# A change to a kernel

A Trainium2 kernel in Tile for eight cores. Each change is traced through the code before it is run; then its result is given, and at the end why.

## The reference

~~~python
import numpy as np
import jax
import jax.numpy as jnp
def _softmax(x, axis=-1):
    return jax.nn.softmax(x, axis=axis)
def _gelu(x):
    return jax.nn.gelu(x, approximate=True)
def _silu(x):
    return jax.nn.silu(x)
def _sigmoid(x):
    return jax.nn.sigmoid(x)
def _layernorm(x, axis=-1, eps=1e-05):
    m = jnp.mean(x, axis=axis, keepdims=True)
    v = jnp.var(x, axis=axis, keepdims=True)
    return (x - m) / jnp.sqrt(v + eps)
def _scatter_add(tgt, idx, src, axis=0):
    return tgt.at[idx].add(src)
def _segment_sum(src, seg, n):
    return jax.ops.segment_sum(src, seg, n)
kernel_name = 'mk_prb_d1_jaxref_r4_09bffb'
def setup_float32(seed: int=0):
    np.random.seed(seed)
    _w = jnp.asarray
    def _L0_attn_setup():
        import jax, jax.numpy as jnp
        import numpy as np
        import math
        N_EMBD = 512
        N_HEADS = 16
        HEAD_DIM = N_EMBD // N_HEADS
        CTX = 512
        def alibi_bias(seq_len: int, n_heads: int) -> jnp.ndarray:
            i = jnp.arange(seq_len)[:, None]
            j = jnp.arange(seq_len)[None, :]
            pos = jnp.where(j <= i, (j - i).astype(jnp.float32), 0.0)
            slopes = 2.0 ** (-8.0 / jnp.arange(1, n_heads + 1, dtype=jnp.float32))
            return slopes[:, None, None] * pos[None, :, :]
        def causal_mask(seq_len: int) -> jnp.ndarray:
            i = jnp.arange(seq_len)[:, None]
            j = jnp.arange(seq_len)[None, :]
            return jnp.where(j > i, -jnp.inf, 0.0).astype(jnp.float32)
        key = jax.random.key(0)
        k_x, k_qkv, k_o = jax.random.split(key, 3)
        scale = 1.0 / math.sqrt(N_EMBD)
        x = jax.random.normal(k_x, (2, CTX, N_EMBD), dtype=jnp.float32)
        W_qkv = jax.random.normal(k_qkv, (N_EMBD, 3 * N_EMBD), dtype=jnp.float32) * scale
        W_o = jax.random.normal(k_o, (N_EMBD, N_EMBD), dtype=jnp.float32) * scale
        return {'x': x, 'W_qkv': W_qkv, 'W_o': W_o}
    _L0_attn_in = _L0_attn_setup()
    def _L0_ffn_setup():
        import jax, jax.numpy as jnp
        import numpy as np
        B, S, H, E = (4, 512, 512, 8)
        key = jax.random.key(0)
        k_x, k_wg, k_w, k_b = jax.random.split(key, 4)
        x = jax.random.normal(k_x, (B, S, H), dtype=jnp.float32)
        wg = jax.random.normal(k_wg, (H, E), dtype=jnp.float32) * (1.0 / np.sqrt(H))
        W = jax.random.normal(k_w, (E, H, H), dtype=jnp.float32) * (1.0 / np.sqrt(H))
        b = jax.random.normal(k_b, (E, H), dtype=jnp.float32) * 0.01
        return {'x': x, 'wg': wg, 'W': W, 'b': b}
    _L0_ffn_in = _L0_ffn_setup()
    _d = {'L0_attn_x': _L0_attn_in['x'], 'L0_attn_W_qkv': _L0_attn_in['W_qkv'], 'L0_attn_W_o': _L0_attn_in['W_o'], 'L0_ffn_wg': _L0_ffn_in['wg'], 'L0_ffn_W': _L0_ffn_in['W'], 'L0_ffn_b': _L0_ffn_in['b']}
    _x0 = _d['L0_attn_x']
    _d['L0_attn_x'] = jax.random.normal(jax.random.fold_in(jax.random.key(0), 1), (2, 2048, 512), dtype=_x0.dtype)
    del _x0
    return _d
def reference_float32(L0_attn_x, L0_attn_W_qkv, L0_attn_W_o, L0_ffn_wg, L0_ffn_W, L0_ffn_b):
    def _L0_attn_ref(x, W_qkv, W_o):
        import jax, jax.numpy as jnp
        import numpy as np
        import math
        N_EMBD = 512
        N_HEADS = 16
        HEAD_DIM = N_EMBD // N_HEADS
        CTX = 512
        def alibi_bias(seq_len: int, n_heads: int) -> jnp.ndarray:
            i = jnp.arange(seq_len)[:, None]
            j = jnp.arange(seq_len)[None, :]
            pos = jnp.where(j <= i, (j - i).astype(jnp.float32), 0.0)
            slopes = 2.0 ** (-8.0 / jnp.arange(1, n_heads + 1, dtype=jnp.float32))
            return slopes[:, None, None] * pos[None, :, :]
        def causal_mask(seq_len: int) -> jnp.ndarray:
            i = jnp.arange(seq_len)[:, None]
            j = jnp.arange(seq_len)[None, :]
            return jnp.where(j > i, -jnp.inf, 0.0).astype(jnp.float32)
        bsz, seq_len, n_embd = x.shape
        qkv = jnp.einsum('bsd,de->bse', x, W_qkv)
        q, k, v = jnp.split(qkv, 3, axis=-1)
        def to_heads(t):
            return t.reshape(bsz, seq_len, N_HEADS, HEAD_DIM).transpose(0, 2, 1, 3)
        q, k, v = (to_heads(q), to_heads(k), to_heads(v))
        attn = jnp.einsum('bhqd,bhkd->bhqk', q, k) / math.sqrt(HEAD_DIM)
        attn = attn + alibi_bias(seq_len, N_HEADS)[None] + causal_mask(seq_len)[None, None]
        attn = jax.nn.softmax(attn, axis=-1)
        y = jnp.einsum('bhqk,bhkd->bhqd', attn, v)
        y = y.transpose(0, 2, 1, 3).reshape(bsz, seq_len, n_embd)
        return jnp.einsum('bsd,de->bse', y, W_o)
    def _L0_ffn_ref(x, wg, W, b):
        import jax, jax.numpy as jnp
        import numpy as np
        B, S, H, E = (4, 512, 512, 8)
        Bv, Sv, Hv = x.shape
        Ev = W.shape[0]
        xt = x.reshape(-1, Hv)
        logits = xt @ wg
        probs = jax.nn.softmax(logits, axis=-1)
        idx = jnp.argmax(probs, axis=-1)
        gate = jnp.take_along_axis(probs, idx[:, None], axis=1)
        onehot = jax.nn.one_hot(idx, Ev, dtype=x.dtype)
        expert_out = jnp.einsum('nh,eoh->neo', xt, W) + b[None, :, :]
        combine = onehot * gate
        out = jnp.einsum('ne,neo->no', combine, expert_out)
        return out.reshape(Bv, Sv, Hv)
    x = L0_attn_x
    xn = _layernorm(x, axis=-1)
    x = x + _L0_attn_ref(xn, L0_attn_W_qkv, L0_attn_W_o) + _L0_ffn_ref(xn, L0_ffn_wg, L0_ffn_W, L0_ffn_b)
    return x
_drawn_inputs = setup_float32
def setup_float32(seed=0):
    import zlib
    import numpy as np
    out = dict(_drawn_inputs(seed))
    spreads = {}
    factors = {'L0_ffn_b': 8.0}
    for name, (base, spread) in spreads.items():
        noise = np.random.default_rng([zlib.crc32(name.encode()), seed]).standard_normal(out[name].shape)
        drawn = base * np.exp(spread * noise) if base else spread * noise
        out[name] = jnp.asarray(drawn.astype(out[name].dtype))
    for name, factor in factors.items():
        out[name] = (out[name] * factor).astype(out[name].dtype)
    return out
def setup_inputs():
    return {k: jnp.asarray(v).astype(jnp.bfloat16) for k, v in setup_float32(0).items()}
def reference(**inputs):
    out = reference_float32(**{k: v.astype(jnp.float32) for k, v in inputs.items()})
    return jax.tree.map(lambda v: v.astype(jnp.bfloat16), out)
~~~

## The kernel

This version passes the check below.

~~~python
import math
import ml_dtypes
import numpy as np
import concourse.bass as bass
import concourse.tile as tile
from concourse import mybir
dt = mybir.dt
BF, F32 = dt.bfloat16, dt.float32
AF = mybir.ActivationFunctionType
ALU = mybir.AluOpType
AX = mybir.AxisListType
G8 = [list(range(8))]
NR = 28
def input_shard_spec():
    return {"L0_ffn_W": (("core_a", "core_b", "hbm"), None, None)}
def _bf(a):
    return np.asarray(a, np.float32).astype(ml_dtypes.bfloat16)
def _pieces(v):
    out, r = [], np.float64(np.float32(v))
    for _ in range(3):
        p = np.float64(_bf(r).astype(np.float32))
        out.append(p)
        r = r - p
    return out
def _alibi_tables():
    t = np.zeros((4, 2, 2, NR, 2, 2048), np.float32)
    pos = np.arange(2048)
    blk, loc = (pos // 128) * 128, pos % 128
    for hc in range(4):
        for half in range(2):
            for z in range(2):
                h = 4 * hc + half + 2 * z
                slope = np.float32(2.0) ** np.float32(-8.0 / (h + 1))
                s = _pieces(slope)
                q, k = t[hc, half, z, :, 0], t[hc, half, z, :, 1]
                for r in range(3):
                    k[r], q[r] = blk, s[r]
                    k[3 + r], q[3 + r] = loc, s[r]
                    k[6 + r], q[6 + r] = s[r], -blk
                    k[9 + r], q[9 + r] = s[r], -loc
    for r in range(16):
        t[:, :, :, 12 + r, 0] = (pos % 128) // 8 < r
    return _bf(t)
def kernel(tc: tile.TileContext, ins: dict, outs: list) -> None:
    nc = tc.nc
    x, wqkv, wo = ins["L0_attn_x"], ins["L0_attn_W_qkv"], ins["L0_attn_W_o"]
    wg, we, eb = ins["L0_ffn_wg"], ins["L0_ffn_W"], ins["L0_ffn_b"]
    out = outs[0]
    P = 128
    tabs = nc.inline_tensor(_alibi_tables(), name="alibi_tabs")
    sc = 1.0 / math.sqrt(32.0)
    full0 = np.zeros((4, 2, P, 2, 512), np.float32)
    for i in range(2):
        for z in range(2):
            r0 = 64 * z + (32 if i == 0 else 0)
            full0[:, i, r0 : r0 + NR] = _alibi_tables().astype(np.float32)[:, i, z, :, :, 0:512]
    tabs0 = nc.inline_tensor(_bf(full0), name="alibi_tabs0")
    kd = np.zeros((P, 2, P), np.float32)
    for half in range(2):
        for z in (0, 64):
            for rr in range(16):
                kd[z + (44 if half == 0 else 12) + rr, half, 8 * rr : 8 * rr + 8] = -1e30
    kdd = nc.inline_tensor(_bf(kd), name="kstep")
    from contextlib import ExitStack
    with ExitStack() as st:
        cst = st.enter_context(tc.sbuf_pool(name="cst", bufs=1))
        big = st.enter_context(tc.sbuf_pool(name="big", bufs=3))
        wk = st.enter_context(tc.sbuf_pool(name="wk", bufs=4))
        sm = st.enter_context(tc.sbuf_pool(name="sm", bufs=4))
        pp = st.enter_context(tc.sbuf_pool(name="pp", bufs=6))
        ps_s = st.enter_context(tc.psum_pool(name="ps_s", bufs=2))
        ps_a = st.enter_context(tc.psum_pool(name="ps_a", bufs=2))
        ps_o = st.enter_context(tc.psum_pool(name="ps_o", bufs=2))
        pid = nc.sync.partition_id()
        pida = nc.scalar.partition_id()
        pidt = nc.tensor.partition_id()
        b4 = (pidt // 4) * 4
        xl = cst.tile([P, 4, 512], BF, name="xl", tag="xl")
        xlv = x[bass.ds(pid // 4, 1), 0:512, :].rearrange("b (i p) d -> p (b i) d", p=P)
        xo = cst.tile([P, 4, 512], BF, name="xo")
        wq = cst.tile([P, 4, 3, P], BF, name="wq")
        wv = wqkv[:, :].rearrange("(k p) (s c) -> p k s c", p=P, s=3)
        warm = sm.tile([P, 1], F32, name="warm", bufs=1)
        nc.vector.memset(warm[:], 0.0)
        nc.scalar.activation(warm[:], warm[:], AF.Exp)
        nc.sync.dma_start(out=xl[:, 0, :], in_=xlv[:, 0, :])
        nc.sync.dma_start(out=xl[:, 1, :], in_=xlv[:, 1, :])
        def load_own(eng, p, gs):
            xv = x[bass.ds(p // 4, 1), :, :].rearrange("b (g z j c) d -> j (b z) c g d", z=2, j=4, c=64)
            for z in range(2):
                eng.dma_start(
                    out=xo[64 * z : 64 * z + 64, gs, :],
                    in_=xv[bass.ds(p % 4, 1), z, :, gs, :].rearrange("a c g d -> (a c) g d"),
                )
        load_own(nc.scalar, pida, slice(0, 2))
        nc.sync.dma_start(out=xl[:, 2:4, :], in_=xlv[:, 2:4, :])
        tab = [[cst.tile([P, 2, n], BF, name=f"tab{i}{r}") for r, n in enumerate((512, 1536))] for i in range(2)]
        def load_tab0(i, eng, p):
            eng.dma_start(
                out=tab[i][0][:], in_=tabs0[bass.ds(p % 4, 1), i, :, :, :].rearrange("a r s n -> (a r) s n")
            )
        def load_tab1(i):
            for z in range(2):
                base = 64 * z + (32 if i % 2 == 0 else 0)
                nc.sync.dma_start(
                    out=tab[i][1][base : base + NR, :, :],
                    in_=tabs[bass.ds(pid % 4, 1), i, z, :, :, 512:2048].rearrange("a r s n -> (a r) s n"),
                )
        for s, eng, p in ((0, nc.scalar, pida), (1, nc.scalar, pida), (2, nc.sync, pid)):
            eng.dma_start(out=wq[:, :, s, :], in_=wv[:, :, s, bass.ds((p % 4) * P, P)])
        load_tab0(0, nc.sync, pid)
        load_tab0(1, nc.scalar, pida)
        ident = cst.tile([P, P], BF, name="ident")
        nhalf = cst.tile([P, 4], F32, name="nhalf")
        zx = cst.tile([P, 512], BF, name="zx")
        nc.gpsimd.memset(zx[:], 0.0)
        nc.gpsimd.memset(nhalf[:], -0.5)
        nc.gpsimd.memset(ident[:], 0.0)
        nc.gpsimd.affine_select(
            out=ident[:], in_=ident[:], compare_op=ALU.not_equal, fill=1.0,
            base=0, pattern=[[-1, P]], channel_multiplier=1,
        )
        msk = cst.tile([P, 4], F32, name="msk")
        nc.vector.memset(msk[:], 0.0)
        for h in range(2):
            for z in range(2):
                rows = slice(64 * z + 32 * h, 64 * z + 32 * h + 32)
                nc.vector.memset(msk[rows, h : h + 1], sc)
                nc.vector.memset(msk[rows, 2 + h : 3 + h], 1.0)
        for i in range(2):
            (nc.vector if i % 2 else nc.gpsimd).memset(tab[i][1][:].bitcast(dt.uint32), 0)
        cau = cst.tile([P, 2, P], BF, name="cau")
        for i, (keep, fill) in enumerate(((3.0e38, 0.0), (0.0, -1e30))):
            nc.gpsimd.memset(cau[:, i, :], keep)
            nc.gpsimd.affine_select(
                out=cau[:, i, :], in_=cau[:, i, :], compare_op=ALU.is_ge, fill=fill, base=0, pattern=[[1, P]],
                channel_multiplier=-1,
            )
        kst = cst.tile([P, 2, P], BF, name="kst")
        load_own(nc.sync, pid, slice(2, 4))
        for i in range(2):
            load_tab1(i)
        nc.sync.dma_start(out=kst[:], in_=kdd[:, :, :])
        wet = cst.tile([P, 4, 512], BF, name="wet", tag="xl")
        nc.sync.dma_start(out=wet[:], in_=we[0, :, :].rearrange("(t p) h -> p t h", p=P))
        wgt = cst.tile([P, 4, 8], BF, name="wgt")
        nc.sync.dma_start(out=wgt[:], in_=wg[:, :].rearrange("(k p) e -> p k e", p=P))
        ebt = cst.tile([P, 512], BF, name="ebt")
        wot = cst.tile([P, 4, 512], BF, name="wot")
        nc.sync.dma_start(out=wot[:], in_=wo[:, :].rearrange("(k p) o -> p k o", p=P))
        def keep_busy(n, w=512, wide=False):
            pw = ps_s.tile([P, 2, 512], F32, name="S")[:, 0, :] if wide else ps_o.tile([P, 512], F32, name="pw", tag="o")[:]
            for _ in range(n):
                nc.tensor.matmul(pw[:, 0:w], zx[:, 0:P], zx[:, 0:w], start=True, stop=True)
        def whole(task, *args):
            for _ in task(*args):
                pass
        def transpose4(src, dst, cp):
            pt = ps_o.tile([P, 4, P], BF, name="pt", tag="o")
            for k in range(4):
                nc.tensor.transpose(out=pt[:, k, :], in_=src[:, k * P : (k + 1) * P], identity=ident[:])
            cp(dst, pt[:])
        vcopy = lambda o, i: nc.vector.tensor_copy(o, i)
        scopy = lambda o, i: nc.scalar.copy(o, i)
        QT = [[cst.tile([P, 512], BF, name=f"q{g}{h}") for h in range(2)] for g in range(4)]
        KT = [[cst.tile([P, 512], BF, name=f"k{g}{h}") for h in range(2)] for g in range(4)]
        KD = [[cst.tile([P, 512], BF, name=f"kd{g}{h}") for h in range(2)] if g > 1 else None for g in range(4)]
        VT = [cst.tile([P, 4, 4, 33], BF, name=f"v{g}") for g in range(4)]
        xno = cst.tile([P, 4, 512], BF, name="xno")
        xoT = [cst.tile([P, 4, P], BF, name=f"xoT{g}") for g in range(4)]
        XL = [cst.tile([P, 4, 256], BF, name=f"XL{z}") for z in range(2)]
        XA = [None] + [big.tile([P, 8, 8, 64], BF, name=f"XA{g}", tag="b") for g in range(1, 4)]
        mv = cst.tile([P, 4, 2], F32, name="mv")
        rs = cst.tile([P, 4], F32, name="rs")
        mvl = cst.tile([P, 4, 2], F32, name="mvl")
        rsl = cst.tile([P, 4], F32, name="rsl")
        def stats(src, mv, rs, *tiles):
            n = max(tiles) + 1 - min(tiles)
            bs = sm.tile([P, 3, 6], F32, name="bs")
            for k, i in enumerate(tiles):
                nc.vector.bn_stats(out=bs[:, k, :], in_=src[:, i, :])
            for k, i in enumerate(tiles):
                nc.vector.bn_aggr(out=mv[:, i, :], in_=bs[:, k, :])
            i0 = min(tiles)
            ve = sm.tile([P, 4], F32, name="ve")
            nc.vector.tensor_scalar_add(ve[:, 0:n], mv[:, i0 : i0 + n, 1], 1e-5)
            nc.gpsimd.tensor_tensor(out=rs[:, i0 : i0 + n], in0=ve[:, 0:n], in1=nhalf[:, 0:n], op=ALU.pow)
        def apply(src, mv, rs, i, dst):
            nc.vector.tensor_scalar(
                out=dst, in0=src[:, i, :], scalar1=mv[:, i, 0:1], scalar2=rs[:, i : i + 1],
                op0=ALU.subtract, op1=ALU.mult,
            )
        def share_x(i):
            with tc.collective(replica_groups=G8, shared_outs=[XA[i][:]], sems=1, stream=f"s{i % 2}") as cc:
                (recv,) = cc.sems
                inc = cc.remote_dma_broadcast_einops(
                    XA[i][:], xoT[i][:].rearrange("p k (z c) -> p (k z) c", z=2), remote_sem=recv,
                    repeat="R p k c -> S p k R c",
                )
                cc.wait_inc(recv, inc, acquire=[XA[i][:]])
        def qk_in(g, k, z):
            if g == 0:
                return XL[z][:, k, :]
            if z is None:
                return XA[g][:, 2 * k : 2 * k + 2, bass.ds(b4, 4), :].rearrange("p z r c -> p z (r c)")
        def v_in(g, k, i):
            z, h = i // 2, i % 2
            if g == 0:
                return XL[z][:, k, h * P : (h + 1) * P]
            return XA[g][:, 2 * k + z, bass.ds(b4 + 2 * h, 2), :].rearrange("p r c -> p (r c)")
        def prep(g, s, z=None):
            lo, n = (0, 512) if z is None else (256 * z, 256)
            if s < 2:
                dst = (QT, KT)[s][g]
                ps = ps_o.tile([P, n], F32, name="pqk", tag="o")
                for k in range(4):
                    nc.tensor.matmul(ps[:], wq[:, k, s, :], qk_in(g, k, z), start=(k == 0), stop=(k == 3))
                for h in range(2):
                    nc.vector.scalar_tensor_tensor(
                        out=dst[h][:, lo : lo + n], in0=ps[:], scalar=msk[:, 2 * s + h : 2 * s + h + 1],
                        in1=tab[h][g > 0][:, s, lo + (g - 1) * 512 * (g > 0) : lo + (g - 1) * 512 * (g > 0) + n], op0=ALU.mult, op1=ALU.add,
                    )
                return
            if z == 1:
                ps = ps_s.tile([P, 2, 512], F32, name="S")[:, 0, 0:n].rearrange("p (i h d) -> p i h d", i=2, h=4)
            else:
                ps = ps_o.tile([P, n // P, 4, 32], F32, name="pv", tag="o")[:]
            for i in range(n // P):
                for k in range(4):
                    nc.tensor.matmul(
                        ps[:, i, :, :], v_in(g, k, lo // P + i), wq[:, k, 2, :], start=(k == 0), stop=(k == 3)
                    )
            (vcopy if (g, z) in ((0, 0), (1, None), (3, None)) else scopy)(VT[g][:, lo // P : (lo + n) // P, :, 0:32], ps)
        def key_steps(g):
            for h in range(2):
                nc.vector.tensor_tensor(
                    out=KD[g][h][:].rearrange("p (a c) -> p a c", c=P),
                    in0=KT[g][h][:].rearrange("p (a c) -> p a c", c=P),
                    in1=kst[:, h : h + 1, :].to_broadcast([P, 4, P]), op=ALU.add,
                )
        zer = cst.tile([P, 264], BF, name="zer")
        yT = [cst.tile([P, 2, 4, 2, 64], BF, name=f"yT{g}") for g in range(4)]
        LMAX = 2.0**60
        y7 = cst.tile([P, 8, 80], BF, name="y7")
        yr7 = cst.tile([P, 8, 144], BF, name="yr7")
        lim = cst.tile([P, 8, 8], F32, name="lim")
        okm = cst.tile([P, 8], F32, name="okm")
        nc.gpsimd.memset(y7[:, :, 73:80], 0.0)
        nc.gpsimd.memset(yr7[:, :, 0:64], 0.0)
        class Attn:
            def __init__(self, t):
                self.t, self.g, self.c0 = t, t // 2, (t % 2) * 256
                others = [(m, h) for m in range(t) for h in range(2)]
                self.units = others[0:2] + [(t, 0), (t, 1)] + others[2:]
                self.P = {}
                self.acc = None
            def qk(self, n):
                m, half = self.units[n]
                diag = m == self.t
                g, c0 = self.g, self.c0
                S = ps_s.tile([P, 2, 512], F32, name="S")
                for j in range(2):
                    kb = 2 * m + j
                    parts = [(KT, 0, 256, j * 256)]
                    tri = diag and g <= 1
                    if diag:
                        tb = KT if tri else KD
                        parts = [(tb, 0, P, 0), (KT, P, P, P)] if j == 0 else [(tb, P, P, 256)]
                    for tb, q0, n_, c in parts:
                        low = tri and c in (0, 256)
                        for hh in range(2):
                            z = slice(64 * hh, 64 * hh + 64)
                            nc.tensor.matmul(
                                S[:, hh, c : c + n_],
                                tb[kb // 4][half][z, (kb % 4) * P : (kb % 4 + 1) * P],
                                QT[g][half][z, c0 + q0 : c0 + q0 + n_],
                                start=True, stop=not low, skip_group_check=low,
                            )
                        for hh in range(2 if low else 0):
                            nc.tensor.matmul(
                                S[:, hh, c : c + n_], ident[:], cau[:, 1, :], start=False, stop=True,
                                skip_group_check=True,
                            )
                w = 384 if diag else 512
                Pt = pp.tile([P, 2, 512], BF, name="Pt")
                nc.scalar.activation(Pt[:, :, 0:w], S[:, :, 0:w], AF.Exp)
                self.P[n] = Pt
            def mask(self, n):
                if self.units[n][0] != self.t or self.g <= 1:
                    return
                dg = self.P[n][:].rearrange("p h (j c) -> p h j c", j=2)[:, :, :, 0:P]
                nc.vector.tensor_tensor(
                    out=dg, in0=dg, in1=cau[:, 0, :].unsqueeze(1).unsqueeze(1).to_broadcast([P, 2, 2, P]), op=ALU.min
                )
            def pv(self, n):
                m, half = self.units[n]
                diag = m == self.t
                if self.acc is None:
                    self.acc = ps_a.tile([P, 2, 4, 33], F32, name="acc")
                    nc.tensor.matmul(
                        self.acc[:], zer[:, 0:P], zer[:], start=True, stop=False, skip_group_check=True
                    )
                Pt = self.P.pop(n)
                for j in range(2):
                    kb = 2 * m + j
                    for hh in range(2):
                        head = half + 2 * hh
                        for qb in range(1 if diag and j else 0, 2):
                            c = 256 + (qb - 1) * P if diag and j else j * 256 + qb * P
                            nc.tensor.matmul(
                                self.acc[:, qb, head, :], Pt[:, hh, c : c + P], VT[kb // 4][:, kb % 4, head, :],
                                start=False, stop=(n == len(self.units) - 1), skip_group_check=True,
                            )
            def norm(self):
                acc = self.acc
                rec = sm.tile([P, 2, 4, 1], F32, name="rec")
                nc.vector.reciprocal(rec[:], acc[:, :, :, 32:33])
                self.y = wk.tile([P, 2, 4, 32], BF, name="y", bufs=2)
                nc.vector.tensor_tensor(
                    out=self.y[:], in0=acc[:, :, :, 0:32], in1=rec[:].to_broadcast([P, 2, 4, 32]), op=ALU.mult
                )
                nc.vector.tensor_tensor(
                    out=lim[:, self.t, :].rearrange("p (a h) -> p a h", a=2), in0=acc[:, :, :, 32], in1=rec[:, :, :, 0],
                    op=ALU.max,
                )
            def trans(self, slow=False):
                pt = ps_o.tile([P, 2, P], BF, name="pty", tag="o")
                for qb in range(2):
                    nc.tensor.transpose(
                        out=pt[:, qb, :], in_=self.y[:, qb, :, :].rearrange("p h d -> p (h d)"), identity=ident[:]
                    )
                z = self.t % 2
                dst = yT[self.g][:, :, :, z, :]
                if self.t == 7 and not slow:
                    dst = y7[:, :, 0:64].rearrange("p (b j) c -> p b j c", b=2)
                    nc.vector.scalar_tensor_tensor(
                        out=y7[:, :, 64:72], in0=lim[:, 7:8, :].to_broadcast([P, 8, 8]), scalar=LMAX,
                        in1=okm[:].unsqueeze(1).to_broadcast([P, 8, 8]), op0=ALU.is_le, op1=ALU.mult,
                    )
                nc.vector.tensor_copy(
                    dst, pt[:].rearrange("p a (h c) -> p (a h) c", c=64).unsqueeze(1).to_broadcast([P, 2, 4, 64])
                )
                if slow:
                    return
                if self.t == 6:
                    ok = sm.tile([P, 56], F32, name="ok", bufs=1)
                    nc.vector.tensor_scalar(
                        out=ok[:], in0=lim[:, 0:7, :].rearrange("p t f -> p (t f)"), scalar1=LMAX, scalar2=None,
                        op0=ALU.is_le,
                    )
                    nc.vector.tensor_reduce(
                        out=okm[:], in_=ok[:].rearrange("p (t f) -> p f t", f=8), axis=AX.X, op=ALU.min
                    )
        Wall = [cst.tile([P, 8, 512], BF, name=f"Wall{k}") for k in range(4)]
        wT = cst.tile([P, 4, 512], BF, name="wT")
        acc_m = cst.tile([P, 4, 512], F32, name="acc_m")
        gate = cst.tile([P, 4], F32, name="gate")
        slot = cst.tile([P, 4], dt.int32, name="slot")
        slot8 = cst.tile([P, 4], dt.int32, name="slot8")
        ovi = cst.tile([P, 3], dt.int32, name="ovi")
        xsb = cst.tile([P, 8, 512], BF, name="xsb")
        xsd = nc.dram_tensor("xsd", [11 * P, 512], BF).ap()
        ysd = nc.dram_tensor("ysd", [11 * P, 512], BF).ap()
        combT = cst.tile([P, 512], BF, name="combT")
        def share_w(k):
            pt = ps_o.tile([P, 4, P], BF, name="pt", tag="o")
            for tt in range(4):
                nc.tensor.transpose(out=pt[:, tt, :], in_=wet[:, tt, k * P : (k + 1) * P], identity=ident[:])
            (vcopy if k in (0, 3) else scopy)(wT[:, k, :], pt[:].rearrange("p a b -> p (a b)"))
            with tc.collective(replica_groups=G8, shared_outs=[Wall[k][:]], sems=1, stream=f"s{k % 2}") as cc:
                (recv,) = cc.sems
                inc = cc.remote_dma_broadcast_einops(
                    Wall[k][:], wT[:, k, :], remote_sem=recv, repeat="R p f -> S p R f"
                )
                cc.wait_inc(recv, inc, acquire=[Wall[k][:]])
        iota8 = cst.tile([P, 8], F32, name="iota8")
        ones = cst.tile([P, P], BF, name="ones")
        upr = cst.tile([P, P], BF, name="upr")
        cb = cst.tile([P, 4, P], BF, name="cb")
        nt = lambda n, sh, d=F32: sm.tile([P] + sh, d, name=n, bufs=1)
        sgs, nmean, ixf, ssum = nt("sgs", [8]), nt("nmean", [4]), nt("ixf", [4]), nt("ssum", [4])
        lg, mx, el, lt = nt("lg", [4, 8]), nt("mx", [4]), nt("el", [4, 8]), nt("lt", [4, 8])
        oh = nt("oh", [4, 8], BF)
        n8, m1, m2, pos, xs = nt("n8", [8]), nt("m1", [4, 8]), nt("m2", [4, 8]), nt("pos", [4]), nt("xs", [4])
        run = [nt(f"run{i}", [16]) for i in range(2)]
        ovm, ovs = nt("ov", [3, 8]), nt("ovs", [3])
        for g in range(4):
            nc.gpsimd.memset(VT[g][:, :, :, 32:33], 1.0)
        nc.gpsimd.memset(zer[:], 0.0)
        def constants():
            nc.gpsimd.memset(ebt[:], 0.0)
            nc.sync.dma_start(out=ebt[0:8, :], in_=eb[:, :])
            nc.gpsimd.iota(
                iota8[:], pattern=[[1, 8]], base=0, channel_multiplier=0, allow_small_or_imprecise_dtypes=True
            )
            nc.gpsimd.memset(ones[:], 1.0)
            nc.gpsimd.affine_select(
                out=upr[:], in_=ones[:], compare_op=ALU.is_gt, fill=0.0, base=0, pattern=[[1, P]],
                channel_multiplier=-1,
            )
            nc.gpsimd.memset(cb[:], 0.0)
            for i in range(2):
                nc.gpsimd.memset(run[i][:], 0.0)
        xrs = [None] * 4
        per_tok = lambda t: t[:].unsqueeze(2).to_broadcast([P, 4, 8])
        per_exp = lambda t, n=4: t.unsqueeze(1).to_broadcast([P, n, 8])
        def route_t(i):
            xrs[i] = wk.tile([P, 4, P], BF, name="xr", bufs=4)
            transpose4(xo[:, i, :], xrs[i][:], vcopy)
        def route_s():
            sg = ps_o.tile([P, 8], F32, name="sg", tag="o")
            for k in range(4):
                nc.tensor.matmul(sg[:], ones[:], wgt[:, k, :], start=(k == 0), stop=(k == 3))
            nc.vector.tensor_copy(sgs[:], sg[:])
            nc.vector.tensor_scalar_mul(nmean[:], mv[:, :, 0], -1.0)
        def route_l():
            pl = ps_o.tile([P, 4, 8], F32, name="pl", tag="o")
            for i in range(4):
                for k in range(4):
                    nc.tensor.matmul(pl[:, i, :], xrs[i][:, k, :], wgt[:, k, :], start=(k == 0), stop=(k == 3))
            tt = nc.vector.tensor_tensor
            tt(out=lg[:], in0=per_tok(nmean), in1=per_exp(sgs[:]), op=ALU.mult)
            tt(out=lg[:], in0=lg[:], in1=pl[:], op=ALU.add)
            tt(out=lg[:], in0=lg[:], in1=per_tok(rs), op=ALU.mult)
            nc.vector.reduce_max(out=mx[:], in_=lg[:], axis=AX.X)
            tt(out=lg[:], in0=lg[:], in1=per_tok(mx), op=ALU.subtract)
            nc.scalar.activation(el[:], lg[:], AF.Exp)
            nc.vector.tensor_scalar(out=lt[:], in0=lg[:], scalar1=0.0, scalar2=8.0, op0=ALU.is_lt, op1=ALU.mult)
            tt(out=lt[:], in0=lt[:], in1=per_exp(iota8[:]), op=ALU.add)
            nc.vector.tensor_reduce(out=ixf[:], in_=lt[:], axis=AX.X, op=ALU.min)
            tt(out=oh[:], in0=per_exp(iota8[:]), in1=per_tok(ixf), op=ALU.is_equal)
        def route_c():
            cum = ps_o.tile([P, 4, 8], F32, name="cum", tag="o")
            nc.tensor.matmul(cum[:], upr[:], oh[:], start=True, stop=False)
            for i in range(3):
                nc.tensor.matmul(
                    cum[:, i + 1 :, :], ones[:], oh[:, i : i + 1, :].to_broadcast([P, 3 - i, 8]),
                    start=False, stop=(i == 2),
                )
            tot = ps_o.tile([P, 8], F32, name="tot", tag="o")
            for i in range(4):
                nc.tensor.matmul(tot[:], ones[:], oh[:, i, :], start=(i == 0), stop=(i == 3))
            tt = nc.vector.tensor_tensor
            tt(out=m1[:], in0=oh[:], in1=cum[:], op=ALU.mult)
            nc.vector.tensor_scalar(out=n8[:], in0=tot[:], scalar1=128.0, scalar2=None, op0=ALU.is_gt)
            for lim in (256.0, 384.0):
                nc.vector.scalar_tensor_tensor(
                    out=n8[:], in0=tot[:], scalar=lim, in1=n8[:], op0=ALU.is_gt, op1=ALU.add
                )
            nc.vector.reduce_sum(out=pos[:], in_=m1[:], axis=AX.X)
            tt(out=run[0][:, 8:16], in0=n8[:], in1=run[1][:, 0:8], op=ALU.add)
            for i, d in enumerate((1, 2, 4)):
                a, b_ = run[i % 2], run[(i + 1) % 2]
                tt(out=b_[:, 8:16], in0=a[:, 8:16], in1=a[:, 8 - d : 16 - d], op=ALU.add)
        def route_d():
            tt = nc.vector.tensor_tensor
            inc = run[1][:, 8:16]
            tt(out=n8[:], in0=inc, in1=n8[:], op=ALU.subtract)
            nc.vector.reduce_sum(out=ssum[:], in_=el[:], axis=AX.X)
            tt(out=m2[:], in0=oh[:], in1=per_exp(n8[:]), op=ALU.mult)
            nc.vector.reciprocal(gate[:], ssum[:])
            nc.vector.reduce_sum(out=xs[:], in_=m2[:], axis=AX.X)
            tt(out=cb[:, :, 0:8], in0=oh[:], in1=per_tok(gate), op=ALU.mult)
            tt(out=xs[:], in0=xs[:], in1=ixf[:], op=ALU.subtract)
            nc.vector.tensor_scalar(out=xs[:], in0=xs[:], scalar1=128.0, scalar2=896.0, op0=ALU.mult, op1=ALU.add)
            nc.vector.scalar_tensor_tensor(
                out=xs[:], in0=pos[:], scalar=128.0, in1=xs[:], op0=ALU.is_ge, op1=ALU.mult
            )
            tt(out=xs[:], in0=xs[:], in1=pos[:], op=ALU.add)
            nc.vector.scalar_tensor_tensor(
                out=xs[:], in0=ixf[:], scalar=128.0, in1=xs[:], op0=ALU.mult, op1=ALU.add
            )
            nc.vector.tensor_copy(slot[:], xs[:])
            nc.vector.tensor_scalar(out=slot8[:], in0=xs[:], scalar1=1023.0, scalar2=None, op0=ALU.min)
            nc.vector.tensor_scalar(
                out=y7[:, :, 72:73], in0=inc[:, 7:8].unsqueeze(1).to_broadcast([P, 8, 1]), scalar1=0.5, scalar2=None,
                op0=ALU.is_lt,
            )
            dispatch()
            for c in ((0, 2), (2, 4), (4, 8)):
                nc.sync.dma_start(
                    out=xsb[:, c[0] : c[1], :],
                    in_=xsd[c[0] * P : c[1] * P, :].rearrange("(s p) d -> p s d", p=P),
                )
        def dispatch():
            sc = []
            for i in range(4):
                d = nc.gpsimd.indirect_dma_start(
                    out=xsd[:, :], out_offset=bass.IndirectOffsetOnAxis(ap=slot[:, i : i + 1], axis=0),
                    in_=xno[:, i, :], in_offset=None,
                )
                for p in sc:
                    tc.declare_no_dep(d.ins, p.ins, reason="every token has a slot of its own")
                sc.append(d)
        def route_b():
            pt = ps_o.tile([P, 4, P], BF, name="ptc", tag="o")
            for i in range(4):
                nc.tensor.transpose(out=pt[:, i, :], in_=cb[:, i, :], identity=ident[:])
            nc.scalar.copy(combT[:], pt[:].rearrange("p a b -> p (a b)"))
        xts = [None] * 11
        def expert_t(c):
            xts[c] = wk.tile([P, 4, P], BF, name="xt", bufs=2)
            transpose4(xsb[:, c % 8, :], xts[c][:], vcopy)
        def expert(c):
            xt = xts[c]
            if c >= 8:
                oe = nc.tensor.value_load(ovi[0:1, c - 8 : c - 7], min_val=0, max_val=7)
            ps = ps_o.tile([P, 512], F32, name="pm", tag="o")
            for k in range(4):
                w = Wall[k][:, c, :] if c < 8 else Wall[k][:, bass.ds(oe, 1), :].rearrange("p a f -> p (a f)")
                nc.tensor.matmul(ps[:], xt[:, k, :], w, start=(k == 0), stop=(k == 3))
                if k == 1:
                    yield
            ys = wk.tile([P, 512], BF, name="ys", bufs=2)
            nc.vector.tensor_copy(ys[:], ps[:])
            nc.sync.dma_start(out=ysd[c * P : (c + 1) * P, :], in_=ys[:])
        def gather(slot=slot8, tiles=range(4)):
            for i in tiles:
                nc.gpsimd.indirect_dma_start(
                    out=xsb[:, i, :], out_offset=None, in_=ysd[:, :],
                    in_offset=bass.IndirectOffsetOnAxis(ap=slot[:, i : i + 1], axis=0),
                )
        def overflow():
            inc = run[1][:, 8:16]
            nc.vector.tensor_tensor(
                out=ovm[:], in0=per_exp(inc, 3), in1=iota8[:, 0:3].unsqueeze(2).to_broadcast([P, 3, 8]), op=ALU.is_le
            )
            nc.vector.reduce_sum(out=ovs[:], in_=ovm[:], axis=AX.X)
            nc.vector.tensor_scalar(out=ovi[:], in0=ovs[:], scalar1=7.0, scalar2=None, op0=ALU.min)
            zero_slots(8, 11)
            dispatch()
            nc.sync.dma_start(
                out=xsb[:, 0:3, :], in_=xsd[8 * P : 11 * P, :].rearrange("(s p) d -> p s d", p=P),
            )
            for c in range(8, 11):
                expert_t(c)
                whole(expert, c)
            gather(slot)
            combine(3)
        def combine(i):
            nc.vector.scalar_tensor_tensor(
                out=acc_m[:, i, :], in0=xsb[:, i, :], scalar=gate[:, i : i + 1], in1=xo[:, i, :],
                op0=ALU.mult, op1=ALU.add,
            )
        ov = out[:, :, :].rearrange("b (g z j c) d -> g z c b j d", z=2, j=4, c=64)
        yrs = [None] * 4
        def exchange(g, z=None):
            if yrs[g] is None:
                yrs[g] = wk.tile([P, 8, 2, 64], BF, name=f"yr{g}", bufs=1)
                if z == 0:
                    nc.vector.memset(yrs[g][:, :, 1, :], 0.0)
            yr = yrs[g][:].rearrange("p r z c -> p r (z c)") if z is None else yrs[g][:, :, z, :]
            src = yT[g][:].rearrange("p b j z c -> p (b j) (z c)")
            if z is not None:
                src = yT[g][:].rearrange("p b j z c -> p (b j) z c")[:, :, z, :]
            if (g, z) == (3, 1):
                yr, src = yr7[:, :, 64:144], y7[:]
            with tc.collective(replica_groups=G8, shared_outs=[yr], sems=1, stream="y") as cc:
                (recv,) = cc.sems
                inc = cc.remote_dma_broadcast_einops(yr, src, remote_sem=recv, rearrange="R p S f -> S p R f")
                cc.wait_inc(recv, inc, acquire=[yr])
        def finish(g, z=None):
            yr = yrs[g]
            zs = [0, 1] if z is None else [z]
            ps_ = slice(64 * zs[0], 64 * zs[-1] + 64)
            last = (g, z) == (3, 1)
            n = 256 if last else 512
            ps = [ps_o.tile([P, n], F32, name="pwo", tag="o") for _ in range(512 // n)]
            for i, p in enumerate(ps):
                nc.tensor.matmul(
                    p[:], combT[:, g * P : (g + 1) * P], ebt[:, n * i : n * i + n], start=True, stop=False
                )
            if last:
                keep_busy(4, wide=True)
            yield
            og = None if not last else wk.tile([P, 512], BF, name="og", bufs=2)
            for i, p in enumerate(ps):
                for q in range(4):
                    y = yr[:, bass.ds(b4 + q, 1), :, :].rearrange("p a z c -> p (a z c)")
                    if last:
                        y = yr7[:, bass.ds(b4 + q, 1), 0:P].rearrange("p a c -> p (a c)")
                    nc.tensor.matmul(p[:], y, wot[:, q, n * i : n * i + n], start=False, stop=(q == 3))
                    yield
                if og is None:
                    og = wk.tile([P, 512], BF, name="og", bufs=2)
                if g < 3:
                    nc.vector.tensor_tensor(out=acc_m[:, g, :], in0=p[:], in1=xo[:, g, :], op=ALU.add)
                    yield
                    nc.vector.scalar_tensor_tensor(
                        out=og[:], in0=xsb[:, g, :], scalar=gate[:, g : g + 1], in1=acc_m[:, g, :],
                        op0=ALU.mult, op1=ALU.add,
                    )
                    break
                c = slice(n * i, n * i + n)
                nc.vector.tensor_tensor(out=og[ps_, c], in0=p[ps_, :], in1=acc_m[ps_, g, c], op=ALU.add)
            oa = big.tile([P, 8, 512], BF, name="oa", tag="b")
            with tc.collective(replica_groups=G8, shared_outs=[oa[ps_, :, :]], sems=1, stream=f"o{(g + (z or 0)) % 2}") as cc:
                (recv,) = cc.sems
                inc = cc.remote_dma_broadcast_einops(
                    oa[ps_, :, :], og[ps_, :], remote_sem=recv, repeat="R p f -> S p R f"
                )
                cc.wait_inc(recv, inc, acquire=[oa[ps_, :, :]])
            for b in range(2):
                for zz in zs:
                    nc.sync.dma_start(
                        out=ov[g, zz, :, b, :, :], in_=oa[64 * zz : 64 * zz + 64, 4 * b : 4 * b + 4, :]
                    )
        flag = sm.tile([P, 2], dt.int32, name="flag", bufs=1)
        def count_safe():
            n_ok = sm.tile([P, 16], F32, name="n_ok", bufs=1)
            nc.vector.tensor_reduce(
                out=n_ok[:], in_=yr7[:, :, 128:144].rearrange("p r c -> p c r"), axis=AX.X, op=ALU.add
            )
            n_bf = sm.tile([P, 2], BF, name="n_bf", bufs=1)
            nc.vector.tensor_reduce(out=n_ok[:, 15:16], in_=n_ok[:, 0:8], axis=AX.X, op=ALU.add)
            nc.vector.tensor_scalar(out=n_bf[:, 0:1], in0=n_ok[:, 15:16], scalar1=63.5, scalar2=None, op0=ALU.is_gt)
            nc.vector.tensor_scalar(out=n_bf[:, 1:2], in0=n_ok[:, 8:9], scalar1=7.5, scalar2=None, op0=ALU.is_gt)
            pf = ps_o.tile([P, 2], F32, name="pf", tag="o")
            nc.tensor.matmul(pf[:], ones[:], n_bf[:], start=True, stop=True)
            nc.vector.tensor_scalar(out=flag[:], in0=pf[:], scalar1=P - 0.5, scalar2=None, op0=ALU.is_lt)
        def slow_slice(a):
            a.y = wk.tile([P, 2, 4, 32], BF, name="y", bufs=2)
            for qb in range(2):
                i, g = 2 * a.t + qb, a.g
                q0, n = (i % 4) * P, (i + 1) * P
                for head in range(4):
                    half, zs = head % 2, slice(64 * (head // 2), 64 * (head // 2) + 64)
                    S = big.tile([P, 2048], F32, name="Sr", tag="b")
                    for c in range(g + 1):
                        w = min(512, n - 512 * c)
                        ps = ps_o.tile([P, 512], F32, name="sl", tag="o")
                        nc.tensor.matmul(
                            ps[:, 0:w], QT[g][half][zs, q0 : q0 + P], KT[c][half][zs, 0:w], start=True, stop=True
                        )
                        nc.vector.tensor_copy(S[:, 512 * c : 512 * c + w], ps[:, 0:w])
                    nc.gpsimd.affine_select(
                        out=S[:, n - P : n], in_=S[:, n - P : n], compare_op=ALU.is_ge, fill=-1e30,
                        base=0, pattern=[[-1, P]], channel_multiplier=1,
                    )
                    m = sm.tile([P, 1], F32, name="m")
                    nc.vector.reduce_max(out=m[:], in_=S[:, 0:n], axis=AX.X)
                    nc.vector.tensor_scalar_mul(m[:], m[:], -1.0)
                    E_ = big.tile([P, 2048], BF, name="Er", tag="b")
                    nc.scalar.activation(E_[:, 0:n], S[:, 0:n], AF.Exp, bias=m[:])
                    acc = ps_a.tile([P, 33], F32, name="acc")
                    for c in range(g + 1):
                        nb = min(4, i + 1 - 4 * c)
                        pt = ps_o.tile([P, 4, P], BF, name="pt", tag="o")
                        for k in range(nb):
                            kb = 4 * c + k
                            nc.tensor.transpose(
                                out=pt[:, k, :], in_=E_[:, kb * P : (kb + 1) * P], identity=ident[:]
                            )
                        et = wk.tile([P, 4, P], BF, name="xt", bufs=2)
                        nc.vector.tensor_copy(et[:, 0:nb, :], pt[:, 0:nb, :])
                        for k in range(nb):
                            nc.tensor.matmul(
                                acc[:], et[:, k, :], VT[c][:, k, head, :],
                                start=(c == 0 and k == 0), stop=(4 * c + k == i),
                            )
                    rec = sm.tile([P, 1], F32, name="rc")
                    nc.vector.reciprocal(rec[:], acc[:, 32:33])
                    nc.vector.tensor_scalar(
                        out=a.y[:, qb, head, :], in0=acc[:, 0:32], scalar1=rec[:], scalar2=None, op0=ALU.mult
                    )
            a.trans(slow=True)
        xnl = [None] * 4
        def ap_local(i):
            xnl[i] = wk.tile([P, 512], BF, name="xnl", bufs=2)
            apply(xl, mvl, rsl, i, xnl[i][:])
        def tr_local(i):
            transpose4(xnl[i][:], XL[i // 2][:, :, (i % 2) * P : (i % 2 + 1) * P], scopy)
        def tr_own(i):
            transpose4(xno[:, i, :], xoT[i][:], vcopy if i == 3 else scopy)
            share_x(i)
        ats = [Attn(t) for t in range(8)]
        E = mybir.EngineType
        def lead():
            keep_busy(14)
            stats(xl, mvl, rsl, 0, 1)
            stats(xo, mv, rs, 1)
            ap_local(0)
            tr_local(0)
            ap_local(1)
            tr_local(1)
            apply(xo, mv, rs, 1, xno[:, 1, :])
            stats(xl, mvl, rsl, 2, 3)
            tr_own(1)
            constants()
            prep(0, 0, 0)
            ap_local(2)
            ap_local(3)
            prep(0, 1, 0)
            keep_busy(2, wide=True)
            tr_local(2)
            tr_local(3)
            stats(xo, mv, rs, 0, 2, 3)
            ats[0].qk(0)
            ats[0].qk(1)
            prep(0, 2, 0)
            prep(0, 0, 1)
            prep(0, 1, 1)
            prep(0, 2, 1)
            apply(xo, mv, rs, 2, xno[:, 2, :])
            ats[0].pv(0)
            ats[0].pv(1)
            tr_own(2)
            ats[0].norm()
        def zero_slots(lo=0, hi=8):
            nc.sync.dma_start(
                out=xsd[lo * P : hi * P, :].rearrange("(s p) d -> p s d", p=P),
                in_=zx[:].unsqueeze(1).to_broadcast([P, hi - lo, 512]),
            )
        seq = [(a, n) for a in ats[1:] for n in range(len(a.units))]
        plan = {
            0: [(prep, 1, 0)],
            1: [(prep, 1, 1)],
            2: [(prep, 1, 2), (apply, xo, mv, rs, 3, xno[:, 3, :]), (zero_slots,)],
            3: [(tr_own, 3), (ats[0].trans,), (apply, xo, mv, rs, 0, xno[:, 0, :])],
            4: [(share_w, 0), (route_t, 0)],
            5: [(route_t, 1)],
            6: [(route_t, 2)],
            7: [(route_t, 3), (route_s,)],
            8: [(route_l,)],
            9: [(share_w, 1)],
            10: [(route_c,)],
            11: [(prep, 2, 0), (share_w, 2)],
            12: [(route_d,), (prep, 2, 1)],
            14: [(prep, 2, 2), (key_steps, 2)],
            15: [(share_w, 3)],
            16: [(prep, 3, 0)],
            17: [(route_b,)],
            18: [(prep, 3, 1)],
            20: [(prep, 3, 2)],
            21: [(key_steps, 3)],
        }
        add = lambda p, *task: plan.setdefault(p, []).append(task)
        def parts(task, args, *steps):
            it = task(*args)
            for p in steps:
                add(p, next, it, None)
        for c in range(8):
            add(22 + 2 * c, expert_t, c)
            parts(expert, (c,), 25 + 2 * c, 25 + 2 * c)
        add(41, gather, slot8, (0, 1))
        add(57, combine, 3)
        for g in range(3):
            parts(finish, (g,), *(
                (39, 40, 41, 42, 43, 43, 46), (46, 47, 47, 48, 49, 49, 49), (53, 54, 55, 56, 57, 57, 59),
            )[g])
        add(46, gather, slot8, (2, 3))
        parts(finish, (3, 0), 61, 63, 64, 64, 65, 65)
        for p in (51, 52, 58, 60, 62, 66, 67, 68, 69):
            add(p, keep_busy, 1, 320)
        LAG = 4
        with tc.manual_schedule(engines={E.PE, E.Pool, E.DVE, E.Activation}):
            lead()
            pend = []
            for i in range(len(seq) + LAG):
                if i < len(seq):
                    a, n = seq[i]
                    a.qk(n)
                tasks = plan.get(i, ())
                if i >= LAG and seq[i - LAG][1] == 0:
                    for task in tasks:
                        task[0](*task[1:])
                    tasks = ()
                if i >= LAG:
                    a, n = seq[i - LAG]
                    if i == len(seq) + 3:
                        keep_busy(1)
                    a.pv(n)
                    if i == len(seq) + LAG - 1:
                        keep_busy(3)
                    if n == len(a.units) - 1:
                        a.norm()
                        pend.append((i, a))
                if 0 <= i - 1 < len(seq):
                    a, n = seq[i - 1]
                    a.mask(n)
                if pend and (pend[0][0] < i - 1 or i == len(seq) + LAG - 1):
                    a = pend.pop()[1]
                    a.trans()
                    if a.g == 3:
                        exchange(3, a.t % 2)
                    elif a.t % 2:
                        exchange(a.g)
                for task in tasks:
                    task[0](*task[1:])
            whole(finish, 3, 1)
            count_safe()
        full = nc.values_load(flag[0:1, 1:2], min_val=0, max_val=1)
        unsafe = nc.values_load(flag[0:1, 0:1], min_val=0, max_val=1)
        with tc.If(full + unsafe > 0):
            with tc.If(full > 0):
                overflow()
            with tc.If(unsafe > 0):
                for a in ats:
                    slow_slice(a)
                    if a.t % 2:
                        exchange(a.g)
            for g in range(4):
                whole(finish, g)
~~~

## The check

Each version is built for the chip and then run in the instruction-level simulator with its race detector on. The run must end, and the outputs must be finite and agree with the reference within bounds. A version can fail by a data race, a semaphore race, a deadlock, NaN or inf, wrong values, a read of memory that it has not written, or a refusal by the build. The simulator fills memory that was never written with NaN and refuses most reads of bytes that still belong to an earlier tile. Tile gives a tile its slot at its first write; tiles of one tag take their slots in the order in which the code first writes them, while other ready work may be reordered; a deadlock over slots is found when the kernel is built.

## Change 1, to the kernel above

~~~diff
--- before.py
+++ after.py
@@ -147,7 +147,6 @@
         nc.sync.dma_start(out=wgt[:], in_=wg[:, :].rearrange("(k p) e -> p k e", p=P))
         ebt = cst.tile([P, 512], BF, name="ebt")
         wot = cst.tile([P, 4, 512], BF, name="wot")
-        nc.sync.dma_start(out=wot[:], in_=wo[:, :].rearrange("(k p) o -> p k o", p=P))
         def keep_busy(n, w=512, wide=False):
             pw = ps_s.tile([P, 2, 512], F32, name="S")[:, 0, :] if wide else ps_o.tile([P, 512], F32, name="pw", tag="o")[:]
             for _ in range(n):
@@ -706,6 +705,8 @@
             ats[0].pv(1)
             tr_own(2)
             ats[0].norm()
+        def load_wo():
+            nc.sync.dma_start(out=wot[:], in_=wo[:, :].rearrange("(k p) o -> p k o", p=P))
         def zero_slots(lo=0, hi=8):
             nc.sync.dma_start(
                 out=xsd[lo * P : hi * P, :].rearrange("(s p) d -> p s d", p=P),
@@ -715,7 +716,7 @@
         plan = {
             0: [(prep, 1, 0)],
             1: [(prep, 1, 1)],
-            2: [(prep, 1, 2), (apply, xo, mv, rs, 3, xno[:, 3, :]), (zero_slots,)],
+            2: [(prep, 1, 2), (apply, xo, mv, rs, 3, xno[:, 3, :])],
             3: [(tr_own, 3), (ats[0].trans,), (apply, xo, mv, rs, 0, xno[:, 0, :])],
             4: [(share_w, 0), (route_t, 0)],
             5: [(route_t, 1)],
@@ -727,8 +728,9 @@
             11: [(prep, 2, 0), (share_w, 2)],
             12: [(route_d,), (prep, 2, 1)],
             14: [(prep, 2, 2), (key_steps, 2)],
-            15: [(share_w, 3)],
-            16: [(prep, 3, 0)],
+            15: [(prep, 3, 0)],
+            16: [(share_w, 3)],
+            24: [(load_wo,)],
             17: [(route_b,)],
             18: [(prep, 3, 1)],
             20: [(prep, 3, 2)],
~~~

### Trace

1. The diff in order.
 - Hunk 1 removes the early `wot` load on the sync queue.
 - Hunk 2 adds `load_wo()`, the same DMA as a function.
 - Hunk 3 removes `(zero_slots,)` from plan step 2. That task wrote DRAM `xsd` rows 0..1023 from `zx`.
 - Hunk 4 swaps steps 15 and 16, so `prep(3, 0)` runs at 15 and `share_w(3)` at 16. It also adds `load_wo` at 24.

2. `wot`: who writes it before its first read? The reader is `finish`: `nc.tensor.matmul(p[:], y, wot[:, q, ...])`. `parts(finish, (0,), 39, 40, ...)` makes the trip at 39 the bias matmuls up to the first `yield`; the trip at 40 reads `wot` with q=0. `load_wo` is traced at 24, so Tile records a write followed by a read of one tile. The tile is [128, 4, 512] bf16, has its own tag in `cst` with bufs=1, and keeps its shape. The source view is unchanged, and SP may issue a plain DMA. The order closes through the RAW dependency.

3. Does key 24 survive the later `add` calls? `add` uses `plan.setdefault(p, []).append(task)`. At c=1, `add(22 + 2 * c, expert_t, c)` appends to the existing list, so step 24 holds `load_wo` and then `expert_t(1)`. The name `load_wo` is defined before `plan`. `seq` has 2·(2+...+8) = 70 entries and the loop runs 74 trips, so 24 is reached.

4. The swap: does `prep(3, 0)` at 15 read `XA[3]` too early? `tr_own(3)` runs at 3 and calls `share_x(3)`, whose `cc.wait_inc(recv, inc, acquire=[XA[i][:]])` precedes the reader. `tab[h][1]` and `wq` were loaded before the lead. `share_w(3)` at 16 writes `Wall[3]`; its first reader is `expert(0)` at 25, whose first advance does k=0 and 1 and whose second, also at 25, does k=2 and 3. That is still later. On stream `s1` the order stays `share_x(1)`, `share_x(3)`, `share_w(1)`, `share_w(3)`. Both tasks take tag `o` slots and evacuate them inside the task, so the two-slot rotation does not become circular.

5. `xsd`: who now writes the rows that are read? The remaining `zero_slots(8, 11)` call sits inside `overflow()`, covers rows 1024..1407 only, and runs after the main pass under `tc.If(full > 0)`. For rows 0..1023 the writers left are the four scatters in `dispatch()`: `out=xsd[:, :], out_offset=...slot[:, i : i + 1]`, with `in_=xno[:, i, :]`. Each writes 128 rows, 4 × 128 = 512 rows in all, one per token.

6. Which rows do the scatters reach? The slot is `128·ixf + pos` while `pos < 128`, and an overflow index from 1024 upward otherwise. `pos` is the count of earlier tokens with the same expert. With 512 tokens over 8 experts, about 64 per expert would land in rows 128e..128e+63. Whatever the routing, at most 512 of the 1024 rows are written, so at least 512 stay unwritten on every core.

7. Which rows are read? `route_d` issues `nc.sync.dma_start(out=xsb[:, c[0] : c[1], :], in_=xsd[c[0] * P : c[1] * P, :]...)` for (0,2), (2,4) and (4,8). Together these cover all 1024 rows. At least 512 rows of 512 bf16 values therefore come from DRAM holding the never-written fill, NaN. No other line initialises `xsd`: `nc.dram_tensor("xsd", ...)` only allocates it.

8. Could the NaN stay harmless? `expert_t` transposes `xsb[:, c % 8, :]`, so an unused slot would become a NaN column of `xt`. `expert` uses `xt[:, k, :]` as the stationary operand, hence a NaN there, if nothing refused it, would reach the `ps` row of that unused slot, then `ys`, then `ysd`. `gather` takes only rows named by `slot8`, so the final output might avoid it if the transpose keeps rows apart. The Trainium skill describes a PE transpose as a matmul against identity in transpose mode; it does not say how NaN is treated there. Either way the `xsb` load reads the never-written rows of `xsd`.

9. Weighing. The `wot` move and the swap close by their data dependencies. Removal of the zeroing is met on every schedule and every routing, at the `xsb` load following the scatters. It is a read of unwritten DRAM, which the simulator represents as NaN, so non-finite values on the way are the expected sign; a report worded as an unwritten read is the close alternative. The forecast is failure by NaN.

Verdict before the run: it produces NaN or inf (chance of passing: 6 in 100).

### Result

The version produced NaN or inf.

~~~text
concourse.bass_interp.WorkerFailure: Worker process crashed during simulation: 1 (exit code 1), 2 (exit code 1), 3 (exit code 1), 4 (exit code 1), 5 (exit code 1), 6 (exit code 1), 7 (exit code 1), 8 (exit code 1)
Worker 1 raised bass_rust.NonfiniteError: xsd has 68096 nan elements, 51.953125%
(The other workers' errors are in this exception's `raised`, and on stderr.)
~~~

## Trying a fix

Steps 5 to 7 found this. 68096 elements at 51.953125% make a 131072-element read, the 256 rows of chunk `(0, 2)`; 133 of its rows were never written. The dropped `(zero_slots,)` must return before `dispatch()`; plan step 2 keeps it well ahead of `route_d`.

~~~diff
--- before.py
+++ after.py
@@ -717,5 +717,5 @@
             0: [(prep, 1, 0)],
             1: [(prep, 1, 1)],
-            2: [(prep, 1, 2), (apply, xo, mv, rs, 3, xno[:, 3, :])],
+            2: [(prep, 1, 2), (apply, xo, mv, rs, 3, xno[:, 3, :]), (zero_slots,)],
             3: [(tr_own, 3), (ats[0].trans,), (apply, xo, mv, rs, 0, xno[:, 0, :])],
             4: [(share_w, 0), (route_t, 0)],
~~~

All 1024 rows of `xsd` are zeroed before the scatters, which Tile orders after that write, so every `xsb` load reads written bytes. The late `load_wo` and the swap of `prep(3, 0)` with `share_w(3)` stay. They ran only partly before the failure, but the first reads of `wot` and `Wall[3]` come later in program order, and the order on stream `s1` is kept. A second fault is unlikely. Chance of passing: 94 in 100.

The patched version passed the check.

The pass confirms that the fill cures the fault; the patched version was not run on a chip. It gives up one part of the change, the removal of that DMA. "the 256 rows of chunk `(0, 2)`" is only likely: the message names `xsd` alone, and block (2, 4) is the same size. "All 1024 rows of `xsd`" should read rows 0 to 1023 of 1408. The late `load_wo` and the swap passed together, neither tested alone. "They ran only partly before the failure" is not shown: the message does not print how far either had run.

## Why change 1 failed

The deciding rule is the check's: never-written memory is filled with NaN, and a DRAM tensor is no exception. Before the change `zero_slots` at plan step 2 wrote rows 0 to 1023, and the scatters of `dispatch()` then overwrote the rows that tokens use, so the block loads of `route_d` found zeros in the unused slots.

On a chip (not run), the unused rows feed only their own slots, if the PE transpose keeps slots apart. `gather` takes the rows in `slot8`, and tokens clamped to 1023 are redone by `overflow()`. Under that condition no printed line carries the unused rows into the final output, whatever bytes they hold.

The trace in hindsight. Steps 5 to 7 decided it, and they hold. Step 8 left open whether NaN reaches the output; the run stopped at `xsd`, so it does not settle that. Of step 9's two wordings, the run gave NaN. The `wot` and swap closures of steps 2 to 4 are supported by the patched version, which keeps both.

To carry over. When a change removes an initial fill of a DRAM buffer that is scattered into by index and read back in whole blocks, count the rows the scatters can write against the rows the block loads read.
